# A change to a kernel

A Trainium2 kernel in raw Bass. Each change is traced through the code before it is run; then its result is given, and at the end why.

## The inputs

From the reference program:

~~~python
kernel_name = 'mk_xattn_ffn_d1_seqx_r8_2a81ad'
~~~

The reference program's inputs, by name, type and shape:

~~~text
x: float32 [128, 64, 128]
ctx_1024: float32 [128, 64, 128]
L0_xattn_Wq: float32 [128, 128]
L0_xattn_bq: float32 [128]
L0_xattn_Wk: float32 [128, 128]
L0_xattn_bk: float32 [128]
L0_xattn_Wv: float32 [128, 128]
L0_xattn_bv: float32 [128]
L0_ffn_W_router: float32 [8, 128]
L0_ffn_b_router: float32 [8]
L0_ffn_experts_inter: float32 [8, 128, 512]
L0_ffn_experts_out: float32 [8, 512, 128]
~~~

## The kernel

This version passes the check below. Parts that the changes do not touch are left out, as marked.

~~~python
import concourse.bass as bass
from concourse import mybir
from contextlib import ExitStack
F32 = mybir.dt.float32
F32R = mybir.dt.float32r
BF16 = mybir.dt.bfloat16
I32 = mybir.dt.int32
U32 = mybir.dt.uint32
ALU = mybir.AluOpType
ACT = mybir.ActivationFunctionType
AX = mybir.AxisListType
P = 128
BATCHES, SEQ, D = 128, 64, 128
HEADS, HD = 16, 8
EXPERTS, INNER, TOP_K = 8, 512, 2
TOKENS = BATCHES * SEQ
CAPACITY = -(-TOKENS * 5 // (EXPERTS * 4))
TILES = TOKENS // P
G = 4
CHUNKS = TILES // G
TOK = G * P
SLOTS = EXPERTS * CAPACITY
SLOT_TILES = CAPACITY // P
ROW_GATE, ROW_TOKEN, ROW = D, D + EXPERTS, D + EXPERTS + 1
NO_SLOT = 16384.0
LN_EPS, L2_EPS = 1e-5, 1e-12
HEAD = 4
RING = 4
IT = INNER // P
DUO = 2 * G
DVE_PER_TURN = 58
PAIR = 2
GROUPS = SLOT_TILES // PAIR
PG = PAIR * P
GROUP_HEAD = 2
class Chunk:
    def __init__(self, it, k):
        self.it, self.k = it, k
    def back(self, n):
        k = self.k - n
        return Chunk(self.it + (k // RING), k % RING)
    @property
    def number(self):
        return self.it * RING + self.k
    @property
    def known(self):
        return isinstance(self.it, int)
    def valid(self):
        return not self.known or 0 <= self.number < CHUNKS
def done(chunk):
    return chunk.number + (1 + HEAD)
class Group:
    def __init__(self, i, j):
        self.i, self.j = i + j // (2 * GROUPS), j % (2 * GROUPS)
        self.par, self.g = self.j // GROUPS, self.j % GROUPS
        self.b = self.j % 2
        self.expert = self.i * 2 + self.par
    def next(self, n):
        return Group(self.i, self.j + n)
    def valid(self):
        return not isinstance(self.i, int) or 0 <= self.i < EXPERTS // 2
def group_done(group):
    return group.i * (2 * GROUPS) + (group.j + 1 + GROUP_HEAD)
# ... lines 64 to 74 left out
def duo_done(chunk):
    return chunk.it * (RING // 2) + (chunk.k // 2 + 1 + HEAD)
class Local:
    def __init__(self, engine, sem):
        self.engine, self.sem, self.count, self.base = engine, sem, 0, 0
    def add(self, instruction):
        instruction.then_inc(self.sem, 1)
        self.count += 1
    def wait(self, apart=None):
        self.engine.wait_ge(self.sem, self.base + self.count)
        if apart is not None:
            self.engine.sem_inc(apart, 1)
def steps(engine, step, local=None, per_turn=0):
    first = RING + 1
    turns = (CHUNKS - 1 - first) // RING
    for s in range(-1, first):
        step(Chunk(s // RING, s % RING))
    start = local.count if local else 0
    with engine.Fori(1, 1 + turns) as i:
        if local:
            local.base, local.count = (i - 1) * per_turn, start
        for k in range(1, 1 + RING):
            step(Chunk(i, k).back(0))
        if local:
            assert local.count - start == per_turn, (local.count - start, per_turn)
    if local:
        local.base, local.count = 0, start + turns * per_turn
    for s in range(first + turns * RING, CHUNKS + 4):
        step(Chunk(s // RING, s % RING))
def build(nc, x, ctx_t, wq_t, bq, wkv_t, bkv, wr_t, br, w_in, w_out, out, slots):
    with ExitStack() as stack:
        def sb(name, shape, dt=F32):
            return stack.enter_context(nc.sbuf_tensor(name, shape, dt))
        def sem(name):
            return stack.enter_context(nc.semaphore(name))
# ... lines 110 to 119 left out
        ident = sb("ident", [P, P])
        head_mask = sb("head_mask", [P, D])
        before = sb("before", [P, P], BF16)
        ones = sb("ones", [P, P], BF16)
        iota8 = sb("iota8", [P, EXPERTS])
# ... lines 125 to 131 left out
        xn = sb("xn", [P, 2, G, D])
        xnt = sb("xnt", [P, TOK])
        qt = sb("qt", [P, 2, TOK])
        kvb = sb("kvb", [P, 2, G, 2, D])
        sq = sb("sq", [P, G, 2, D])
        ss = sb("ss", [P, G, 2, HEADS])
        kv_norm = sb("kv_norm", [P, G, 2, HEADS])
        key_scale = sb("key_scale", [P, G, HEADS])
# ... lines 140 to 144 left out
        sd1 = sb("sd1", [P, G])
        sc1 = sb("sc1", [P, 2, 2, G])
        st2 = sb("st2", [P, 2, G, 6])
        mv2 = sb("mv2", [P, 2, G, 2])
        sd2 = sb("sd2", [P, G])
        sc2 = sb("sc2", [P, 2, 2, G])
        logit = sb("logit", [P, DUO, EXPERTS])
        best = sb("best", [P, DUO, 8])
        best_no = sb("best_no", [P, DUO, 8], U32)
        shifted = sb("shifted", [P, DUO, EXPERTS])
        expo = sb("expo", [P, DUO, EXPERTS])
        total = sb("total", [P, DUO])
        prob = sb("prob", [P, DUO, EXPERTS])
        chosen = sb("chosen", [P, DUO, TOP_K, EXPERTS])
        either = sb("either", [P, DUO, EXPERTS])
        gates = sb("gates", [P, DUO, EXPERTS])
        routed = sb("routed", [P, DUO, EXPERTS], BF16)
        in_chunk = sb("in_chunk", [P, EXPERTS])
        earlier = sb("earlier", [P, 2, EXPERTS], BF16)
        fits = sb("fits", [P, DUO, EXPERTS])
        place = sb("place", [P, DUO, EXPERTS])
        place_k = sb("place_k", [P, DUO, TOP_K, EXPERTS])
        place_f = sb("place_f", [P, DUO, TOP_K])
# ... lines 168 to 181 left out
        ps0, ps1, ps2, ps3 = [stack.enter_context(nc.psum_tensor(f"ps{i}", [P, 1024], F32)) for i in range(4)]
        ps_kv = ps0[:, :].rearrange("p (g a d) -> p g a d", g=G, a=2)
        ps_state = ps1[:, :].rearrange("p (h g d) -> p h g d", h=2, g=G)
        ps_t, ps_q = ps2[:, 0:512], ps2[:, 512:1024]
# ... lines 186 to 196 left out
        ln1_scaled, x_normed, x_turned, xnt_made = map(sem, ("ln1_scaled", "x_normed", "x_turned", "xnt_made"))
        kv_projected, q_projected, qt_made = map(sem, ("kv_projected", "q_projected", "qt_made"))
        v_made, kv_squared, kv_rooted, norms_ready, kn_made = map(
            sem, ("v_made", "kv_squared", "kv_rooted", "norms_ready", "kn_made"))
        bias_ready = sem("bias_ready")
        state_summed, state_made, attended, x1_made = map(
            sem, ("state_summed", "state_made", "attended", "x1_made"))
        ln1_var, ln1_root, ln2_var, ln2_root, ln2_scaled = map(
            sem, ("ln1_var", "ln1_root", "ln2_var", "ln2_root", "ln2_scaled"))
        rows_normed, rows_turned, x2t_made, logits_ready = map(
            sem, ("rows_normed", "rows_turned", "x2t_made", "logits_ready"))
        shift_ready, exp_ready, routed_ready, rank_ready, place_ready = map(
            sem, ("shift_ready", "exp_ready", "routed_ready", "rank_ready", "place_ready"))
        rank_read = sem("rank_read")
        dve_order = sem("dve_order")
# ... lines 212 to 223 left out
        def head_start(engine, *sems):
            for s in sems:
                engine.sem_inc(s, HEAD)
        def group_head_start(engine, *sems):
            for s in sems:
                engine.sem_inc(s, GROUP_HEAD)
# ... lines 230 to 245 left out
            def store(c):
                if not c.valid():
                    return
                sp.wait_ge(x1_made, done(c))
                dst = out_c[c.number] if c.known else \
                    out_c[bass.ds(c.number, 1)].rearrange("c p g d -> (c p) g d")
                sp.dma_start(dst, x1[:, c.k % 2]).then_inc(x1_stored[c.k % 2], 16)
            def fill(c):
                if not c.valid():
                    return
                if not (c.known and c.number < RING):
                    sp.wait_ge(rows_sent[c.k], (c.it + 1) * (G * TOP_K * 16))
                    sp.sem_inc(waits_apart, 1)
                sp.wait_ge(rows_normed, done(c))
                sp.dma_start(rows[:, c.k, :, 0:D], xn2[:, c.k]).then_inc(rows_filled[c.k], 16)
            def step(s):
                load(s.back(-2))
                store(s.back(1))
                if s.k % 2 == 0:
                    fill(s.back(4))
                    fill(s.back(3))
                if s.known and s.number == 0:
                    sp.wait_ge(consts_made, 2)
                    sp.dma_start(out[TOKENS:TOKENS + P, :], empty_row[:, 0:D]).then_inc(dummies_stored, 16)
                    for par in range(2):
                        load_weights(0, par)
# ... lines 272 to 280 left out
            def load_slots(i, par):
                e = i * 2 + par
                src = slots_e[e] if isinstance(e, int) else \
                    slots_e[bass.ds(e, 1)].rearrange("e p j r -> (e p) j r")
                sp.dma_start(xg[:, par], src).then_inc(xg_loaded[par], 16)
# ... lines 286 to 338 left out
            def step(s):
                if s.k % 2 == 0 or not s.back(4).valid():
                    return
                pool.wait_ge(place_ready, duo_done(s.back(5)))
                for h in (5, 4):
                    pool.wait_ge(rows_filled[s.back(h).k], s.back(h).it * 16 + 32)
                pool.sem_inc(waits_apart, 1)
                for j in range(DUO * TOP_K):
                    c = s.back(5 - j // (G * TOP_K))
                    pool.indirect_dma_start(
                        slots[:, :], bass.IndirectOffsetOnAxis(
                            ap=place_no[:, c.k // 2, j:j + 1], axis=0),
                        rows[:, c.k, j // TOP_K % G, :], None, bounds_check=SLOTS - 1, oob_is_err=False,
                    ).then_inc(rows_sent[c.k], 16)
# ... lines 353 to 374 left out
        def _(act):
# ... lines 376 to 379 left out
            def root1(c):
                if not c.valid():
                    return
                act.wait_ge(ln1_var, done(c))
                if not (c.known and c.number < 1):
                    act.wait_ge(ln1_scaled, done(c.back(1)))
                act.activation(sd1[:, :], mv1[:, c.k % 2, :, 1], ACT.Sqrt, bias=eps_sb[:, :]).then_inc(ln1_root, 1)
            def norm1(c):
                if not c.valid():
                    return
                act.wait_ge(ln1_scaled, done(c))
                if not (c.known and c.number < 2):
                    act.wait_ge(x_turned, done(c.back(2)))
                for g in range(G):
                    ins = act.activation(xn[:, c.k % 2, g, :], x_sb[:, c.k, g, :], ACT.Identity,
                                         scale=sc1[:, c.k % 2, 0, g:g + 1], bias=sc1[:, c.k % 2, 1, g:g + 1])
                ins.then_inc(x_normed, 1)
            def step(s):
                n, l = s.back(-1), s.back(2)
                if s.valid():
                    act.wait_ge(x_turned, done(s))
                    if not (s.known and s.number < 1):
                        act.wait_ge(q_projected, done(s.back(1)))
                    act.copy(xnt[:, :], ps_t).then_inc(xnt_made, 1)
                if l.valid():
                    act.wait_ge(ln2_var, done(l))
                    if not (l.known and l.number < 1):
                        act.wait_ge(ln2_scaled, done(l.back(1)))
                    act.activation(sd2[:, :], mv2[:, l.k % 2, :, 1], ACT.Sqrt, bias=eps_sb[:, :]).then_inc(ln2_root, 1)
                root1(n)
                if l.valid():
                    act.wait_ge(ln2_scaled, done(l))
                    if not (l.known and l.number < RING):
                        act.wait_ge(rows_filled[l.k], l.it * 16 + 16)
                    for g in range(G):
                        ins = act.activation(xn2[:, l.k, g, :], x1[:, l.k % 2, g, :], ACT.Identity,
                                             scale=sc2[:, l.k % 2, 0, g:g + 1], bias=sc2[:, l.k % 2, 1, g:g + 1])
                    ins.then_inc(rows_normed, 1)
                if s.k % 2 == 0 and s.back(4).valid():
                    act.wait_ge(shift_ready, duo_done(s.back(4)))
                    act.activation(expo[:, :, :], shifted[:, :, :], ACT.Exp).then_inc(exp_ready, 1)
                if s.valid():
                    act.wait_ge(kv_projected, done(s))
                    if not (s.known and s.number < 1):
                        act.wait_ge(norms_ready, done(s.back(1)))
                    act.activation(sq[:, :, :, :], ps_kv, ACT.Square).then_inc(kv_squared, 1)
                    if not (s.known and s.number < 2):
                        act.wait_ge(state_summed, done(s.back(2)))
                    act.copy(kvb[:, s.k % 2, :, 1, :], ps_kv[:, :, 1, :]).then_inc(v_made, 1)
                norm1(n)
                if s.valid():
                    act.wait_ge(norms_ready, done(s))
                    act.activation(kv_norm[:, :, :, :], ss[:, :, :, :], ACT.Sqrt).then_inc(kv_rooted, 1)
                    act.wait_ge(q_projected, done(s))
                    if not (s.known and s.number < 2):
                        act.wait_ge(attended, done(s.back(2)))
                    act.activation(qt[:, s.k % 2, :], ps_q, ACT.Identity, bias=bq_sb[:, :]).then_inc(qt_made, 1)
                if l.valid():
                    act.wait_ge(rows_turned, done(l))
                    if not (l.known and l.number < 1):
                        act.wait_ge(logits_ready, done(l.back(1)))
                    act.copy(x2t[:, :], ps_t).then_inc(x2t_made, 1)
            steps(act, step)
            group_head_start(act, xgt_high, hid_high, y_made)
            def high_parts(e, par, i):
                act.wait_ge(weights_loaded[par], i * 32 + 32)
                act.wait_ge(experts_added, e + 1)
                act.copy(wi_hi[:, par, :], wi_sb[:, par, :])
                act.copy(wo_hi[:, par, :], wo_sb[:, par, :]).then_inc(weights_high, 1)
            def b_step(n):
                if n.valid():
                    act.wait_ge(up_done, group_done(n))
                    act.wait_ge(down_done, group_done(n.next(-2)))
                    act.activation(hid_hi[:, n.b, :], [ps0, ps1][n.b][:, :], ACT.Relu).then_inc(hid_high, 1)
                t = n.next(1)
                if t.valid():
                    if t.g == 0:
                        high_parts(t.expert, t.par, t.i)
                    act.wait_ge(group_turned, group_done(t))
                    act.wait_ge(up_done, group_done(t.next(-2)))
                    act.copy(xgt_hi[:, t.b, :], ps2[:, 512 * t.b:512 * t.b + PG]).then_inc(xgt_high, 1)
                y = n.next(-1)
                if y.valid():
                    if y.g == 0:
                        act.wait_ge(gates_made, y.expert + 1)
                        act.wait_ge(experts_added, y.expert + 1)
                    act.wait_ge(down_done, group_done(y))
                    for t in range(PAIR):
                        j = y.g * PAIR + t
                        ins = act.activation(y_sb[:, y.par, j, :], ps3[:, 512 * y.b + P * t:512 * y.b + P * (t + 1)],
                                             ACT.Copy, scale=gate[:, y.par, j:j + 1])
                    ins.then_inc(y_made, 1)
            group_steps(b_step)(act)
        @block.vector
        def _(dve):
# ... lines 475 to 481 left out
            for r in range(3):
# ... lines 483 to 489 left out
                if r < 2:
                    order.add(dve.tensor_tensor(bkv_rest[:, :], left[:, :], bkv_part[:, r, :], ALU.subtract))
                    order.wait()
                    left = bkv_rest
            order.wait()
            dve.tensor_copy(bkv_rows[:, :], bkv_rows[:, :]).then_inc(bias_ready, 1)
            def spread(scalars):
                return scalars.broadcast_to([P, DUO, EXPERTS])
            def step(s):
# ... lines 499 to 506 left out
                if gating:
                    dve.wait_ge(logits_ready, done(s.back(3)))
                    order.add(dve.tensor_tensor(logit[:, :, :], ps_logit, spread(br_sb[:, None, :]), ALU.add))
                if n.valid():
                    order.wait(waits_apart)
                    for g in range(G):
                        ins = dve.bn_aggr(mv1[:, n.k % 2, g, :], st1[:, n.k % 2, g, :])
                    ins.then_inc(ln1_var, 1)
                if gating:
                    order.wait(waits_apart)
                    for g in range(DUO):
                        ins = dve.max(best[:, g, :], logit[:, g, :])
                    order.add(ins)
                if l.valid():
                    dve.wait_ge(ln2_root, done(l))
                    order.add(dve.reciprocal(sc2[:, l.k % 2, 0, :], sd2[:, :]))
                if gating:
                    order.wait(waits_apart)
                    dve.tensor_tensor(shifted[:, :, :], logit[:, :, :], spread(best[:, :, 0:1]),
                                      ALU.subtract).then_inc(shift_ready, 1)
                    for g in range(DUO):
                        ins = dve.max_index(best_no[:, g, :], best[:, g, :], logit[:, g, :])
                    order.add(ins)
                elif l.valid():
                    order.wait()
                if l.valid():
                    dve.scalar_tensor_tensor(sc2[:, l.k % 2, 1, :], mv2[:, l.k % 2, :, 0], -1.0,
                                             sc2[:, l.k % 2, 0, :], ALU.mult, ALU.mult).then_inc(ln2_scaled, 1)
                if n.valid():
                    dve.wait_ge(ln1_root, done(n))
                    order.add(dve.reciprocal(sc1[:, n.k % 2, 0, :], sd1[:, :]))
                if n.valid():
                    order.wait()
                    dve.scalar_tensor_tensor(sc1[:, n.k % 2, 1, :], mv1[:, n.k % 2, :, 0], -1.0,
                                             sc1[:, n.k % 2, 0, :], ALU.mult, ALU.mult).then_inc(ln1_scaled, 1)
                if gating:
                    if not n.valid():
                        order.wait()
                    order.add(dve.tensor_tensor(
                        chosen[:, :, :, :], best_no[:, :, 0:TOP_K, None].broadcast_to([P, DUO, TOP_K, EXPERTS]),
                        iota8[:, None, None, :].broadcast_to([P, DUO, TOP_K, EXPERTS]), ALU.is_equal))
                    dve.wait_ge(exp_ready, duo_done(s.back(4)))
                    order.add(dve.tensor_reduce(total[:, :], expo[:, :, :], AX.X, ALU.add))
                    order.wait()
                    order.add(dve.tensor_tensor(either[:, :, :], chosen[:, :, 0, :], chosen[:, :, 1, :], ALU.add))
                    order.add(dve.reciprocal(total[:, :], total[:, :]))
                    order.wait()
                    order.add(dve.tensor_tensor(prob[:, :, :], expo[:, :, :], spread(total[:, :, None]), ALU.mult))
                    order.wait()
                    order.add(dve.tensor_tensor(gates[:, :, :], prob[:, :, :], either[:, :, :], ALU.mult))
                if placing:
                    dve.wait_ge(rank_ready, duo_done(s.back(5)))
                    order.add(dve.scalar_tensor_tensor(fits[:, :, :], ps_rank, float(CAPACITY), routed[:, :, :],
                                                       ALU.is_lt, ALU.mult))
                    order.add(dve.tensor_tensor(place[:, :, :], ps_rank, spread(slot_base[:, None, :]), ALU.add))
                    order.wait()
                    dve.tensor_tensor(place[:, :, :], place[:, :, :], fits[:, :, :], ALU.mult).then_inc(rank_read, 1)
                if a.valid():
                    dve.wait_ge(state_summed, done(a))
                    if not (a.known and a.number < 1):
                        dve.wait_ge(attended, done(a.back(1)))
                    dve.tensor_tensor(state[:, :, :, :].rearrange("p h g d -> p (h g) d"),
                                      ps_state.rearrange("p h g d -> p (h g) d"),
                                      head_mask[:, None, :].broadcast_to([P, 2 * G, D]),
                                      ALU.mult).then_inc(state_made, 1)
                if gating:
                    order.wait()
                    dve.tensor_scalar(routed[:, :, :], gates[:, :, :], 0.0, None, ALU.is_gt).then_inc(routed_ready, 1)
                if s.valid():
                    dve.wait_ge(kv_squared, done(s))
                    order.add(dve.tensor_reduce(ss[:, :, :, :],
                                                sq[:, :, :, :].rearrange("p g a (h i) -> p g a h i", i=HD),
                                                AX.X, ALU.add))
                if placing:
                    dve.wait_ge(rank_read, duo_done(s.back(5)))
                    order.add(dve.tensor_tensor(
                        place_k[:, :, :, :], chosen[:, :, :, :],
                        place[:, :, None, :].broadcast_to([P, DUO, TOP_K, EXPERTS]), ALU.mult))
                if s.valid():
                    order.wait()
                    dve.tensor_scalar(ss[:, :, :, :], ss[:, :, :, :], L2_EPS * L2_EPS, None,
                                      ALU.max).then_inc(norms_ready, 1)
                if gating:
                    dve.wait_ge(routed_ready, duo_done(s.back(4)))
                    order.add(dve.tensor_reduce(in_chunk[:, :], routed[:, :, :].rearrange("p g e -> p e g"),
                                                AX.X, ALU.add))
                    duo = s.back(4).k // 2
                    order.wait()
                    order.add(dve.tensor_tensor(earlier[:, 1 - duo, :], earlier[:, duo, :], in_chunk[:, :], ALU.add))
                if placing:
                    for h in range(2):
                        c = s.back(5 - h)
                        if not (c.known and c.number < RING):
                            dve.wait_ge(rows_sent[c.k], (c.it + 1) * (G * TOP_K * 16))
                        dve.tensor_copy(rows[:, c.k, :, ROW_GATE:ROW_TOKEN], gates[:, G * h:G * (h + 1), :])
                        tiles = token_no[:, c.number * G:c.number * G + G] if c.known else \
                            token_no[:, bass.ds(c.number * G, G)]
                        dve.tensor_copy(rows[:, c.k, :, ROW_TOKEN].bitcast(I32), tiles)
                    if not s.valid():
                        order.wait()
                    order.add(dve.tensor_reduce(place_f[:, :, :], place_k[:, :, :, :], AX.X, ALU.add))
                if s.valid():
                    dve.wait_ge(kv_rooted, done(s))
                    order.add(dve.tensor_tensor(key_scale[:, :, :], kv_norm[:, :, 0, :], kv_norm[:, :, 1, :], ALU.mult))
                if placing:
                    order.wait()
                    dve.tensor_scalar(place_no[:, s.back(5).k // 2, :], place_f[:, :, :].rearrange("p g k -> p (g k)"),
                                      NO_SLOT, None, ALU.add).then_inc(place_ready, 1)
                if s.valid():
                    order.wait()
                    order.add(dve.reciprocal(key_scale[:, :, :], key_scale[:, :, :]))
                    order.wait()
                    if not (s.known and s.number < 2):
                        dve.wait_ge(state_summed, done(s.back(2)))
                    dve.tensor_tensor(kvb[:, s.k % 2, :, 0, :].rearrange("p g (h i) -> p g h i", i=HD),
                                      ps_kv[:, :, 0, :].rearrange("p g (h i) -> p g h i", i=HD),
                                      key_scale[:, :, :, None].broadcast_to([P, G, HEADS, HD]),
                                      ALU.mult).then_inc(kn_made, 1)
                if a.valid():
                    dve.wait_ge(attended, done(a))
                    if not (a.known and a.number < 2):
                        dve.wait_ge(x1_stored[a.k % 2], (a.it * RING + a.k - a.k % 2) * 8)
                        dve.wait_ge(rows_normed, done(a.back(2)))
                    dve.tensor_tensor(x1[:, a.k % 2], x_sb[:, a.k], ps_o, ALU.add).then_inc(x1_made, 1)
                    dve.wait_ge(x1_made, done(a))
                    for g in range(G):
                        ins = dve.bn_stats(st2[:, a.k % 2, g, :], x1[:, a.k % 2, g, :])
                    order.add(ins)
                    order.wait(waits_apart)
                    for g in range(G):
                        ins = dve.bn_aggr(mv2[:, a.k % 2, g, :], st2[:, a.k % 2, g, :])
                    ins.then_inc(ln2_var, 1)
            steps(dve, step, order, DVE_PER_TURN)
            group_head_start(dve, xgt_low, hid_low)
            def low_parts(e, par):
                dve.wait_ge(weights_high, e + 1)
                dve.tensor_tensor(wi_lo[:, par, :], wi_sb[:, par, :], wi_hi[:, par, :].bitcast(F32), ALU.subtract)
                dve.tensor_tensor(wo_lo[:, par, :], wo_sb[:, par, :], wo_hi[:, par, :].bitcast(F32),
                                  ALU.subtract).then_inc(weights_low, 1)
                column = ROW_GATE + e
                src = xg[:, par, :, column] if isinstance(column, int) else \
                    xg[:, par, :, bass.ds(column, 1)].rearrange("p j a -> p (j a)")
                dve.tensor_copy(gate[:, par, :], src).then_inc(gates_made, 1)
            def b_step(n):
                if n.valid():
                    dve.wait_ge(hid_high, group_done(n))
                    dve.wait_ge(down_done, group_done(n.next(-2)))
                    dve.scalar_tensor_tensor(hid_lo[:, n.b, :], [ps0, ps1][n.b][:, :], 0.0,
                                             hid_hi[:, n.b, :].bitcast(F32), ALU.max,
                                             ALU.subtract).then_inc(hid_low, 1)
                t = n.next(1)
                if t.valid():
                    if t.g == 0:
                        dve.wait_ge(xg_loaded[t.par], t.i * 16 + 16)
                        low_parts(t.expert, t.par)
                    dve.wait_ge(xgt_high, group_done(t))
                    dve.tensor_tensor(xgt_lo[:, t.b, :], ps2[:, 512 * t.b:512 * t.b + PG],
                                      xgt_hi[:, t.b, :].bitcast(F32), ALU.subtract).then_inc(xgt_low, 1)
            group_steps(b_step)(dve)
        @block.tensor
        def _(pe):
# ... lines 668 to 670 left out
            pe.wait_ge(small_loaded, 16 * 6)
            pe.wait_ge(bias_ready, 1)
            def step(s):
                if s.valid():
                    pe.wait_ge(x_normed, done(s))
                    if not (s.known and s.number < 3):
                        pe.wait_ge(x2t_made, done(s.back(3)))
                    for g in range(G):
                        ins = pe.transpose(ps_t[:, P * g:P * (g + 1)], xn[:, s.k % 2, g, :], ident[:, :])
                    ins.then_inc(x_turned, 1)
                    pe.wait_ge(ct_loaded[s.k], (s.it + 1) * 16)
                    if not (s.known and s.number < 1):
                        pe.wait_ge(kn_made, done(s.back(1)))
                    for g in range(G):
                        bank = ps0[:, 256 * g:256 * (g + 1)]
                        pe.matmul(bank, ct_sb[:, s.k, P * g:P * (g + 1)], wkv_sb[:, :], start=True, stop=False)
                        ins = pe.matmul(bank, ones[:, :], bkv_rows[:, :], start=False, stop=True)
                    ins.then_inc(kv_projected, 1)
                if s.k % 2 == 1 and s.back(4).valid():
                    r = s.back(5)
                    pe.wait_ge(routed_ready, duo_done(r))
                    pe.matmul(ps_rank, before[:, :], routed[:, :, :], start=True, stop=False)
                    for g in range(1, DUO):
                        pe.matmul(ps_rank[:, g:DUO, :], ones[:, :], routed[:, 0:DUO - g, :], start=False, stop=False)
                    pe.matmul(ps_rank, ones[:, :], earlier[:, r.k // 2, None, :].broadcast_to([P, DUO, EXPERTS]),
                              start=False, stop=True).then_inc(rank_ready, 1)
                a = s.back(1)
                if a.valid():
                    pe.wait_ge(kn_made, done(a))
                    pe.wait_ge(v_made, done(a))
                    if not (a.known and a.number < 1):
                        pe.wait_ge(state_made, done(a.back(1)))
                    for g in range(G):
                        for h in range(2):
                            half = slice(SEQ * h, SEQ * (h + 1))
                            ins = pe.matmul(ps_state[:, h, g, :], kvb[half, a.k % 2, g, 0, :], kvb[half, a.k % 2, g, 1, :],
                                            start=True, stop=True)
                    ins.then_inc(state_summed, 1)
                if s.valid():
                    pe.wait_ge(xnt_made, done(s))
                    if not (s.known and s.number < 1):
                        pe.wait_ge(qt_made, done(s.back(1)))
                    pe.matmul(ps_q, wq_sb[:, :], xnt[:, :], start=True, stop=True).then_inc(q_projected, 1)
                l = s.back(2)
                if l.valid():
                    pe.wait_ge(rows_normed, done(l))
                    if not (s.known and not s.valid()):
                        pe.wait_ge(xnt_made, done(s))
                    for g in range(G):
                        ins = pe.transpose(ps_t[:, P * g:P * (g + 1)], xn2[:, l.k, g, :], ident[:, :])
# ... lines 721 to 732 left out
                if l.valid():
                    pe.wait_ge(x2t_made, done(l))
                    if s.k % 2 == 0 and s.back(4).valid():
                        pe.wait_ge(shift_ready, duo_done(s.back(4)))
                    if s.k % 2 == 1 and s.back(4).valid():
                        pe.wait_ge(rank_read, duo_done(s.back(5)))
                    for g in range(G):
                        ins = pe.matmul(ps_logit[:, l.k % 2 * G + g, :], x2t[:, P * g:P * (g + 1)], wr_sb[:, :], start=True, stop=True)
                    ins.then_inc(logits_ready, 1)
            steps(pe, step)
            group_head_start(pe, group_turned, up_done, down_done)
            def b_step(n):
                if n.valid():
                    if n.g == 0:
                        pe.wait_ge(weights_low, n.expert + 1)
                    pe.wait_ge(xgt_low, group_done(n))
                    pe.wait_ge(hid_low, group_done(n.next(-2)))
                    for t in range(IT):
                        bank = [ps0, ps1][n.b][:, PG * t:PG * (t + 1)]
                        w_hi, w_lo = (w[:, n.par, P * t:P * (t + 1)] for w in (wi_hi, wi_lo))
                        pe.matmul(bank, w_hi, xgt_hi[:, n.b, :], start=True, stop=False)
                        pe.matmul(bank, w_hi, xgt_lo[:, n.b, :], start=False, stop=False)
                        ins = pe.matmul(bank, w_lo, xgt_hi[:, n.b, :], start=False, stop=True)
                    ins.then_inc(up_done, 1)
                t = n.next(1)
                if t.valid():
                    if t.g == 0:
                        pe.wait_ge(xg_loaded[t.par], t.i * 16 + 16)
                    pe.wait_ge(xgt_low, group_done(t.next(-2)))
                    for q in range(PAIR):
                        ins = pe.transpose(ps2[:, 512 * t.b + P * q:512 * t.b + P * (q + 1)],
                                           xg[:, t.par, t.g * PAIR + q, 0:D], ident[:, :])
                    ins.then_inc(group_turned, 1)
                m = n.next(-1)
                if m.valid():
                    pe.wait_ge(hid_low, group_done(m))
                    pe.wait_ge(y_made, group_done(m.next(-2)))
                    for q in range(PAIR):
                        bank = ps3[:, 512 * m.b + P * q:512 * m.b + P * (q + 1)]
                        for t in range(IT):
                            h_hi, h_lo = (h[:, m.b, PG * t + P * q:PG * t + P * (q + 1)] for h in (hid_hi, hid_lo))
                            w_hi, w_lo = (w[:, m.par, D * t:D * (t + 1)] for w in (wo_hi, wo_lo))
                            pe.matmul(bank, h_hi, w_hi, start=(t == 0), stop=False)
                            pe.matmul(bank, h_hi, w_lo, start=False, stop=False)
                            ins = pe.matmul(bank, h_lo, w_hi, start=False, stop=(t == IT - 1))
                    ins.then_inc(down_done, 1)
            group_steps(b_step)(pe)
def kernel(x, ctx_1024, L0_xattn_Wq, L0_xattn_bq, L0_xattn_Wk, L0_xattn_bk, L0_xattn_Wv, L0_xattn_bv,
# ... lines 781 to 798 left out
    drams = [nc.dram_tensor(name + "_dram", a.shape, F32, kind="ExternalInput").ap() for name, a in arrays.items()]
    out = nc.dram_tensor("out_dram", (TOKENS + P, D), F32, kind="ExternalOutput").ap()
    slots = nc.dram_tensor("slots_dram", (SLOTS, ROW), F32).ap()
# ... lines 802 to 805 left out
~~~

## The check

Each version is built for the chip and then run in the instruction-level simulator with its race detector on. The run must end, and the outputs must be finite and agree with the reference within bounds. A version can fail by a data race, a semaphore race, a deadlock, NaN or inf, wrong values, a read of memory that it has not written, or a refusal by the build. The simulator fills memory that was never written with NaN and refuses most reads of bytes that still belong to an earlier tile.

## Change 1, to the kernel above

~~~diff
--- before.py
+++ after.py
@@ -407,6 +407,11 @@
                         act.wait_ge(ln2_scaled, done(l.back(1)))
                     act.activation(sd2[:, :], mv2[:, l.k % 2, :, 1], ACT.Sqrt, bias=eps_sb[:, :]).then_inc(ln2_root, 1)
                 root1(n)
+                if s.valid():
+                    act.wait_ge(kv_projected, done(s))
+                    if not (s.known and s.number < 1):
+                        act.wait_ge(norms_ready, done(s.back(1)))
+                    act.activation(sq[:, :, :, :], ps_kv, ACT.Square).then_inc(kv_squared, 1)
                 if l.valid():
                     act.wait_ge(ln2_scaled, done(l))
                     if not (l.known and l.number < RING):
@@ -415,21 +420,12 @@
                         ins = act.activation(xn2[:, l.k, g, :], x1[:, l.k % 2, g, :], ACT.Identity,
                                              scale=sc2[:, l.k % 2, 0, g:g + 1], bias=sc2[:, l.k % 2, 1, g:g + 1])
                     ins.then_inc(rows_normed, 1)
-                if s.k % 2 == 0 and s.back(4).valid():
-                    act.wait_ge(shift_ready, duo_done(s.back(4)))
-                    act.activation(expo[:, :, :], shifted[:, :, :], ACT.Exp).then_inc(exp_ready, 1)
-                if s.valid():
-                    act.wait_ge(kv_projected, done(s))
-                    if not (s.known and s.number < 1):
-                        act.wait_ge(norms_ready, done(s.back(1)))
-                    act.activation(sq[:, :, :, :], ps_kv, ACT.Square).then_inc(kv_squared, 1)
+                if s.valid():
+                    act.wait_ge(norms_ready, done(s))
+                    act.activation(kv_norm[:, :, :, :], ss[:, :, :, :], ACT.Sqrt).then_inc(kv_rooted, 1)
                     if not (s.known and s.number < 2):
                         act.wait_ge(state_summed, done(s.back(2)))
                     act.copy(kvb[:, s.k % 2, :, 1, :], ps_kv[:, :, 1, :]).then_inc(v_made, 1)
-                norm1(n)
-                if s.valid():
-                    act.wait_ge(norms_ready, done(s))
-                    act.activation(kv_norm[:, :, :, :], ss[:, :, :, :], ACT.Sqrt).then_inc(kv_rooted, 1)
                     act.wait_ge(q_projected, done(s))
                     if not (s.known and s.number < 2):
                         act.wait_ge(attended, done(s.back(2)))
@@ -439,6 +435,10 @@
                     if not (l.known and l.number < 1):
                         act.wait_ge(logits_ready, done(l.back(1)))
                     act.copy(x2t[:, :], ps_t).then_inc(x2t_made, 1)
+                norm1(n)
+                if s.k % 2 == 0 and s.back(4).valid():
+                    act.wait_ge(shift_ready, duo_done(s.back(4)))
+                    act.activation(expo[:, :, :], shifted[:, :, :], ACT.Exp).then_inc(exp_ready, 1)
             steps(act, step)
             group_head_start(act, xgt_high, hid_high, y_made)
             def high_parts(e, par, i):
@@ -507,19 +507,27 @@
                 if gating:
                     dve.wait_ge(logits_ready, done(s.back(3)))
                     order.add(dve.tensor_tensor(logit[:, :, :], ps_logit, spread(br_sb[:, None, :]), ALU.add))
+                if l.valid():
+                    dve.wait_ge(ln2_root, done(l))
+                    order.add(dve.reciprocal(sc2[:, l.k % 2, 0, :], sd2[:, :]))
                 if n.valid():
                     order.wait(waits_apart)
                     for g in range(G):
                         ins = dve.bn_aggr(mv1[:, n.k % 2, g, :], st1[:, n.k % 2, g, :])
                     ins.then_inc(ln1_var, 1)
+                else:
+                    order.wait()
+                if l.valid():
+                    dve.scalar_tensor_tensor(sc2[:, l.k % 2, 1, :], mv2[:, l.k % 2, :, 0], -1.0,
+                                             sc2[:, l.k % 2, 0, :], ALU.mult, ALU.mult).then_inc(ln2_scaled, 1)
                 if gating:
                     order.wait(waits_apart)
                     for g in range(DUO):
                         ins = dve.max(best[:, g, :], logit[:, g, :])
                     order.add(ins)
-                if l.valid():
-                    dve.wait_ge(ln2_root, done(l))
-                    order.add(dve.reciprocal(sc2[:, l.k % 2, 0, :], sd2[:, :]))
+                if n.valid():
+                    dve.wait_ge(ln1_root, done(n))
+                    order.add(dve.reciprocal(sc1[:, n.k % 2, 0, :], sd1[:, :]))
                 if gating:
                     order.wait(waits_apart)
                     dve.tensor_tensor(shifted[:, :, :], logit[:, :, :], spread(best[:, :, 0:1]),
@@ -527,40 +535,26 @@
                     for g in range(DUO):
                         ins = dve.max_index(best_no[:, g, :], best[:, g, :], logit[:, g, :])
                     order.add(ins)
-                elif l.valid():
-                    order.wait()
-                if l.valid():
-                    dve.scalar_tensor_tensor(sc2[:, l.k % 2, 1, :], mv2[:, l.k % 2, :, 0], -1.0,
-                                             sc2[:, l.k % 2, 0, :], ALU.mult, ALU.mult).then_inc(ln2_scaled, 1)
+                elif n.valid():
+                    order.wait()
                 if n.valid():
-                    dve.wait_ge(ln1_root, done(n))
-                    order.add(dve.reciprocal(sc1[:, n.k % 2, 0, :], sd1[:, :]))
-                if n.valid():
-                    order.wait()
                     dve.scalar_tensor_tensor(sc1[:, n.k % 2, 1, :], mv1[:, n.k % 2, :, 0], -1.0,
                                              sc1[:, n.k % 2, 0, :], ALU.mult, ALU.mult).then_inc(ln1_scaled, 1)
-                if gating:
-                    if not n.valid():
-                        order.wait()
-                    order.add(dve.tensor_tensor(
-                        chosen[:, :, :, :], best_no[:, :, 0:TOP_K, None].broadcast_to([P, DUO, TOP_K, EXPERTS]),
-                        iota8[:, None, None, :].broadcast_to([P, DUO, TOP_K, EXPERTS]), ALU.is_equal))
-                    dve.wait_ge(exp_ready, duo_done(s.back(4)))
-                    order.add(dve.tensor_reduce(total[:, :], expo[:, :, :], AX.X, ALU.add))
-                    order.wait()
-                    order.add(dve.tensor_tensor(either[:, :, :], chosen[:, :, 0, :], chosen[:, :, 1, :], ALU.add))
-                    order.add(dve.reciprocal(total[:, :], total[:, :]))
-                    order.wait()
-                    order.add(dve.tensor_tensor(prob[:, :, :], expo[:, :, :], spread(total[:, :, None]), ALU.mult))
-                    order.wait()
-                    order.add(dve.tensor_tensor(gates[:, :, :], prob[:, :, :], either[:, :, :], ALU.mult))
+                if s.valid():
+                    dve.wait_ge(kv_squared, done(s))
+                    order.add(dve.tensor_reduce(ss[:, :, :, :],
+                                                sq[:, :, :, :].rearrange("p g a (h i) -> p g a h i", i=HD),
+                                                AX.X, ALU.add))
                 if placing:
                     dve.wait_ge(rank_ready, duo_done(s.back(5)))
                     order.add(dve.scalar_tensor_tensor(fits[:, :, :], ps_rank, float(CAPACITY), routed[:, :, :],
                                                        ALU.is_lt, ALU.mult))
+                if s.valid():
+                    order.wait()
+                    dve.tensor_scalar(ss[:, :, :, :], ss[:, :, :, :], L2_EPS * L2_EPS, None,
+                                      ALU.max).then_inc(norms_ready, 1)
+                if placing:
                     order.add(dve.tensor_tensor(place[:, :, :], ps_rank, spread(slot_base[:, None, :]), ALU.add))
-                    order.wait()
-                    dve.tensor_tensor(place[:, :, :], place[:, :, :], fits[:, :, :], ALU.mult).then_inc(rank_read, 1)
                 if a.valid():
                     dve.wait_ge(state_summed, done(a))
                     if not (a.known and a.number < 1):
@@ -569,14 +563,12 @@
                                       ps_state.rearrange("p h g d -> p (h g) d"),
                                       head_mask[:, None, :].broadcast_to([P, 2 * G, D]),
                                       ALU.mult).then_inc(state_made, 1)
-                if gating:
-                    order.wait()
-                    dve.tensor_scalar(routed[:, :, :], gates[:, :, :], 0.0, None, ALU.is_gt).then_inc(routed_ready, 1)
-                if s.valid():
-                    dve.wait_ge(kv_squared, done(s))
-                    order.add(dve.tensor_reduce(ss[:, :, :, :],
-                                                sq[:, :, :, :].rearrange("p g a (h i) -> p g a h i", i=HD),
-                                                AX.X, ALU.add))
+                if placing:
+                    order.wait()
+                    dve.tensor_tensor(place[:, :, :], place[:, :, :], fits[:, :, :], ALU.mult).then_inc(rank_read, 1)
+                if s.valid():
+                    dve.wait_ge(kv_rooted, done(s))
+                    order.add(dve.tensor_tensor(key_scale[:, :, :], kv_norm[:, :, 0, :], kv_norm[:, :, 1, :], ALU.mult))
                 if placing:
                     dve.wait_ge(rank_read, duo_done(s.back(5)))
                     order.add(dve.tensor_tensor(
@@ -584,15 +576,19 @@
                         place[:, :, None, :].broadcast_to([P, DUO, TOP_K, EXPERTS]), ALU.mult))
                 if s.valid():
                     order.wait()
-                    dve.tensor_scalar(ss[:, :, :, :], ss[:, :, :, :], L2_EPS * L2_EPS, None,
-                                      ALU.max).then_inc(norms_ready, 1)
-                if gating:
-                    dve.wait_ge(routed_ready, duo_done(s.back(4)))
-                    order.add(dve.tensor_reduce(in_chunk[:, :], routed[:, :, :].rearrange("p g e -> p e g"),
-                                                AX.X, ALU.add))
-                    duo = s.back(4).k // 2
-                    order.wait()
-                    order.add(dve.tensor_tensor(earlier[:, 1 - duo, :], earlier[:, duo, :], in_chunk[:, :], ALU.add))
+                    order.add(dve.reciprocal(key_scale[:, :, :], key_scale[:, :, :]))
+                if placing:
+                    if not s.valid():
+                        order.wait()
+                    order.add(dve.tensor_reduce(place_f[:, :, :], place_k[:, :, :, :], AX.X, ALU.add))
+                if s.valid():
+                    order.wait()
+                    if not (s.known and s.number < 2):
+                        dve.wait_ge(state_summed, done(s.back(2)))
+                    dve.tensor_tensor(kvb[:, s.k % 2, :, 0, :].rearrange("p g (h i) -> p g h i", i=HD),
+                                      ps_kv[:, :, 0, :].rearrange("p g (h i) -> p g h i", i=HD),
+                                      key_scale[:, :, :, None].broadcast_to([P, G, HEADS, HD]),
+                                      ALU.mult).then_inc(kn_made, 1)
                 if placing:
                     for h in range(2):
                         c = s.back(5 - h)
@@ -604,38 +600,48 @@
                         dve.tensor_copy(rows[:, c.k, :, ROW_TOKEN].bitcast(I32), tiles)
                     if not s.valid():
                         order.wait()
-                    order.add(dve.tensor_reduce(place_f[:, :, :], place_k[:, :, :, :], AX.X, ALU.add))
-                if s.valid():
-                    dve.wait_ge(kv_rooted, done(s))
-                    order.add(dve.tensor_tensor(key_scale[:, :, :], kv_norm[:, :, 0, :], kv_norm[:, :, 1, :], ALU.mult))
-                if placing:
-                    order.wait()
                     dve.tensor_scalar(place_no[:, s.back(5).k // 2, :], place_f[:, :, :].rearrange("p g k -> p (g k)"),
                                       NO_SLOT, None, ALU.add).then_inc(place_ready, 1)
-                if s.valid():
-                    order.wait()
-                    order.add(dve.reciprocal(key_scale[:, :, :], key_scale[:, :, :]))
-                    order.wait()
-                    if not (s.known and s.number < 2):
-                        dve.wait_ge(state_summed, done(s.back(2)))
-                    dve.tensor_tensor(kvb[:, s.k % 2, :, 0, :].rearrange("p g (h i) -> p g h i", i=HD),
-                                      ps_kv[:, :, 0, :].rearrange("p g (h i) -> p g h i", i=HD),
-                                      key_scale[:, :, :, None].broadcast_to([P, G, HEADS, HD]),
-                                      ALU.mult).then_inc(kn_made, 1)
                 if a.valid():
                     dve.wait_ge(attended, done(a))
                     if not (a.known and a.number < 2):
                         dve.wait_ge(x1_stored[a.k % 2], (a.it * RING + a.k - a.k % 2) * 8)
                         dve.wait_ge(rows_normed, done(a.back(2)))
                     dve.tensor_tensor(x1[:, a.k % 2], x_sb[:, a.k], ps_o, ALU.add).then_inc(x1_made, 1)
+                if gating:
+                    order.wait()
+                    order.add(dve.tensor_tensor(
+                        chosen[:, :, :, :], best_no[:, :, 0:TOP_K, None].broadcast_to([P, DUO, TOP_K, EXPERTS]),
+                        iota8[:, None, None, :].broadcast_to([P, DUO, TOP_K, EXPERTS]), ALU.is_equal))
+                if a.valid():
                     dve.wait_ge(x1_made, done(a))
                     for g in range(G):
                         ins = dve.bn_stats(st2[:, a.k % 2, g, :], x1[:, a.k % 2, g, :])
                     order.add(ins)
+                if gating:
+                    dve.wait_ge(exp_ready, duo_done(s.back(4)))
+                    order.add(dve.tensor_reduce(total[:, :], expo[:, :, :], AX.X, ALU.add))
+                if a.valid():
                     order.wait(waits_apart)
                     for g in range(G):
                         ins = dve.bn_aggr(mv2[:, a.k % 2, g, :], st2[:, a.k % 2, g, :])
                     ins.then_inc(ln2_var, 1)
+                if gating:
+                    order.wait()
+                    order.add(dve.reciprocal(total[:, :], total[:, :]))
+                    order.add(dve.tensor_tensor(either[:, :, :], chosen[:, :, 0, :], chosen[:, :, 1, :], ALU.add))
+                    order.wait()
+                    order.add(dve.tensor_tensor(prob[:, :, :], expo[:, :, :], spread(total[:, :, None]), ALU.mult))
+                    order.wait()
+                    order.add(dve.tensor_tensor(gates[:, :, :], prob[:, :, :], either[:, :, :], ALU.mult))
+                    order.wait()
+                    dve.tensor_scalar(routed[:, :, :], gates[:, :, :], 0.0, None, ALU.is_gt).then_inc(routed_ready, 1)
+                    dve.wait_ge(routed_ready, duo_done(s.back(4)))
+                    order.add(dve.tensor_reduce(in_chunk[:, :], routed[:, :, :].rearrange("p g e -> p e g"),
+                                                AX.X, ALU.add))
+                    duo = s.back(4).k // 2
+                    order.wait()
+                    order.add(dve.tensor_tensor(earlier[:, 1 - duo, :], earlier[:, duo, :], in_chunk[:, :], ALU.add))
             steps(dve, step, order, DVE_PER_TURN)
             group_head_start(dve, xgt_low, hid_low)
             def low_parts(e, par):
@@ -671,21 +677,28 @@
             pe.wait_ge(small_loaded, 16 * 6)
             pe.wait_ge(bias_ready, 1)
             def step(s):
-                if s.valid():
-                    pe.wait_ge(x_normed, done(s))
-                    if not (s.known and s.number < 3):
-                        pe.wait_ge(x2t_made, done(s.back(3)))
-                    for g in range(G):
-                        ins = pe.transpose(ps_t[:, P * g:P * (g + 1)], xn[:, s.k % 2, g, :], ident[:, :])
-                    ins.then_inc(x_turned, 1)
+                n, a, l = s.back(-1), s.back(1), s.back(2)
+                if s.valid():
                     pe.wait_ge(ct_loaded[s.k], (s.it + 1) * 16)
                     if not (s.known and s.number < 1):
                         pe.wait_ge(kn_made, done(s.back(1)))
+                        pe.wait_ge(v_made, done(s.back(1)))
                     for g in range(G):
                         bank = ps0[:, 256 * g:256 * (g + 1)]
                         pe.matmul(bank, ct_sb[:, s.k, P * g:P * (g + 1)], wkv_sb[:, :], start=True, stop=False)
                         ins = pe.matmul(bank, ones[:, :], bkv_rows[:, :], start=False, stop=True)
                     ins.then_inc(kv_projected, 1)
+                if a.valid():
+                    pe.wait_ge(kn_made, done(a))
+                    pe.wait_ge(v_made, done(a))
+                    if not (a.known and a.number < 1):
+                        pe.wait_ge(state_made, done(a.back(1)))
+                    for g in range(G):
+                        for h in range(2):
+                            half = slice(SEQ * h, SEQ * (h + 1))
+                            ins = pe.matmul(ps_state[:, h, g, :], kvb[half, a.k % 2, g, 0, :], kvb[half, a.k % 2, g, 1, :],
+                                            start=True, stop=True)
+                    ins.then_inc(state_summed, 1)
                 if s.k % 2 == 1 and s.back(4).valid():
                     r = s.back(5)
                     pe.wait_ge(routed_ready, duo_done(r))
@@ -694,24 +707,11 @@
                         pe.matmul(ps_rank[:, g:DUO, :], ones[:, :], routed[:, 0:DUO - g, :], start=False, stop=False)
                     pe.matmul(ps_rank, ones[:, :], earlier[:, r.k // 2, None, :].broadcast_to([P, DUO, EXPERTS]),
                               start=False, stop=True).then_inc(rank_ready, 1)
-                a = s.back(1)
-                if a.valid():
-                    pe.wait_ge(kn_made, done(a))
-                    pe.wait_ge(v_made, done(a))
-                    if not (a.known and a.number < 1):
-                        pe.wait_ge(state_made, done(a.back(1)))
-                    for g in range(G):
-                        for h in range(2):
-                            half = slice(SEQ * h, SEQ * (h + 1))
-                            ins = pe.matmul(ps_state[:, h, g, :], kvb[half, a.k % 2, g, 0, :], kvb[half, a.k % 2, g, 1, :],
-                                            start=True, stop=True)
-                    ins.then_inc(state_summed, 1)
                 if s.valid():
                     pe.wait_ge(xnt_made, done(s))
                     if not (s.known and s.number < 1):
                         pe.wait_ge(qt_made, done(s.back(1)))
                     pe.matmul(ps_q, wq_sb[:, :], xnt[:, :], start=True, stop=True).then_inc(q_projected, 1)
-                l = s.back(2)
                 if l.valid():
                     pe.wait_ge(rows_normed, done(l))
                     if not (s.known and not s.valid()):
@@ -739,6 +739,15 @@
                     for g in range(G):
                         ins = pe.matmul(ps_logit[:, l.k % 2 * G + g, :], x2t[:, P * g:P * (g + 1)], wr_sb[:, :], start=True, stop=True)
                     ins.then_inc(logits_ready, 1)
+                if n.valid():
+                    pe.wait_ge(x_normed, done(n))
+                    if l.valid():
+                        pe.wait_ge(x2t_made, done(l))
+                    elif s.valid():
+                        pe.wait_ge(xnt_made, done(s))
+                    for g in range(G):
+                        ins = pe.transpose(ps_t[:, P * g:P * (g + 1)], xn[:, n.k % 2, g, :], ident[:, :])
+                    ins.then_inc(x_turned, 1)
             steps(pe, step)
             group_head_start(pe, group_turned, up_done, down_done)
             def b_step(n):
~~~

### Trace

**Step 1. The hunks, in order.**
- ACT: `Square` of `ps_kv` moves ahead of `rows_normed`. `kv_norm` Sqrt (`kv_rooted`) moves ahead of the `kvb` V copy (`v_made`). `norm1(n)` and `Exp` go last.
- DVE front: the `sc2` reciprocal and `ln2_scaled` move earlier, and the `sc1` reciprocal moves before `shifted`.
- DVE middle: the `ss` reduce and `norms_ready` come earlier, `place` is split around `state`, and `key_scale`, `kn_made` and `place_f` move earlier.
- DVE end: `chosen`, `total`, `either`, `prob`, `gates`, `routed`, `in_chunk` and `earlier` move behind `x1_made`.
- PE: the transposes of `xn` move from chunk s at the head to chunk n = s+1 at the tail. KV projection is first, with an added wait on `v_made`. State precedes rank.

**Step 2. Does the turn count still equal 58?** The moved adds are, for gating: logit, max, max_index, chosen, total, either, reciprocal, prob, gates, in_chunk, earlier (11 before and after). For placing: fits, place, place_k, place_f (4 and 4). For s: ss, key_scale and its reciprocal (3 and 3). l has 1, printed n has 1, a has 1 in both. No add was gained or lost, so the assertion on `DVE_PER_TURN` holds; hidden adds are unchanged.

**Step 3. PE transposes a chunk ahead.** At s=-1, n=0: PE waits `x_normed` for chunk 0, which ACT gives in `norm1(n)` at its own s=-1. At s=0, ACT waits `x_turned` of 0, already issued. PE at the tail of s=0 takes n=1 and waits `xnt_made` of 0 through the `elif`. At s=10: n=11, l=8; the tail waits `x2t_made` of 8. The `xnt` copy of 10 stands earlier on ACT's strict FIFO, and the transposes of l already waited for it. `ps_t` is therefore free. At s=63, n=64 is invalid and nothing is issued. `xn[:, n.k % 2]` is guarded by `x_turned` of n-2, from PE step s-2. This place is sound.

**Step 4. Is there a cycle in an even step, s=8?** PE kv(8) needs `kn_made`/`v_made` of 7, from step 7. ACT Square(8) needs that and `norms_ready` of 7. DVE needs logits of 5 (PE step 7), `ln2_root` of 6 and `ln1_root` of 9; ACT issues both roots before Square, and DVE has given `ln1_var` before asking for `ln1_root`. `ln2_scaled` of 6 precedes ACT's row normalization. State(7) on PE needs only `state_made` of 6. `exp_ready` comes at ACT's tail, behind x2t(6), needing rows turned on PE, and behind `norm1(9)`, needing `ln1_scaled` given earlier. DVE asks for it after `x1_made`, so PE's logits wait on `shift_ready` is already met. Nothing circles. The attention lines are partly left out; their printed consumer is `attended`.

**Step 5. The odd step, s=9.** PE rank waits `routed_ready` of the duo 4,5, given by DVE at the end of step 8. DVE waits `rank_ready` after `kv_squared` of 9; PE has projected kv(9) and summed state(8) before rank. `rank_read` follows `state_made` of 8, which needs `state_summed` of 8 and `attended` of 7. PE logits(7) wait for `rank_read`, after attention in program order. No cycle here.

**Step 6. Same-engine reads on DVE.** `sc2` reciprocal: the n wait or the new `else: order.wait()` precedes its reader. `sc1` reciprocal: the gating wait or `elif n.valid()` does. `place` and `fits`: the `order.wait()` after state does. `place_k`: the s wait, or `if not s.valid()`, precedes `place_f`. `best_no` is covered before `chosen`; `total` by the wait before `bn_aggr`, and again by the next `order.wait()`. `either` and the reciprocal have one before `prob`. `place_k` at an odd step reads the `chosen` written in the preceding even step, which later waits cover. None of these is exposed.

**Step 7. Buffers shared by ACT and DVE.** `sq` is rewritten only after `norms_ready` of s-1. `ss(s)` follows `kv_rooted` of s-1. `expo` is read by `prob` before the next `shift_ready`, with order waits between. `shifted` is rewritten after `exp_ready` of the duo before. `sc1`'s old reader, `norm1(n-2)`, precedes `root1(n)` on ACT's strict FIFO, and DVE waits for `ln1_root`. These all have an order.

**Step 8. Who reads `ps_kv`, and in which order now?** ACT's new sequence is `act.activation(kv_norm..., ACT.Sqrt).then_inc(kv_rooted, 1)`, a wait on `state_summed` of s-2, then `act.copy(kvb[:, s.k % 2, :, 1, :], ps_kv[:, :, 1, :]).then_inc(v_made, 1)`. DVE waits `kv_rooted`, computes `key_scale` and its reciprocal, then reads `ps_kv[:, :, 0, :]` and increments `kn_made`.
`ps_kv` is `ps0` as (g a d), 4·2·128 fp32. Each g fills 1 KiB, with a=0 its first 512 bytes and a=1 the rest. Bank 0 holds g=0,1 and bank 1 holds g=2,3. Both reads touch both banks, on all 128 partitions.
Before the change, the V copy stood ahead of the Sqrt on ACT, so `kv_rooted` implied it was complete. Is there another edge? DVE waits on no `v_made`. Its `state_summed` wait is for s-2 and says nothing of V(s). ACT has no wait on `kn_made` before the copy. The added `pe.wait_ge(v_made, done(s.back(1)))` orders only PE's next overwrite. No edge joins the two reads.

**Step 9. Does read against read count?** The bytes are disjoint and both only read. But the Trainium skill's PSUM page says ScalarE and VectorE must not access one bank × quadrant together, names ScalarE-read with VectorE-read as measured to raise `PSUM_COLLISION`, and says disjoint columns do not help. For chunk 0, ACT starts a 512-element copy right after Sqrt: about 172+512 cycles at 1.2 GHz, near 570 ns. DVE does two 64-element operations, then its 512-element read, which can start inside that window. The overlap is likely in time as well as unordered. Whether the detector applies the rule to two reads is not visible in the printed lines.

**Step 10. Weighing.** Counts, cycles, `ps_t` reuse and DVE's own order hold. The one fault is the lost order between V's copy and K's scaled read in both banks of `ps0`, met at chunk 0 and every chunk after. Values in a plain model would stay right and nothing hangs, so the forecast is a PSUM bank conflict reported as a data race. The remaining doubt is whether read pairs are checked.

Verdict before the run: it fails with a data race (chance of passing: 35 in 100).

### Result

The version failed with a data race.

~~~text
PsumBankConflict: PSUM bank conflict (core 0): DVE READ(ps0) and the earlier Activation READ(ps0) both use PSUM bank 0, partitions 0-31, and nothing orders them: the earlier instruction is Activation instruction #10 and engine DVE is only synchronized with Activation instructions through #9.
Prior Instruction I-831 : ACT TensorCopy out=[dt.float32@kvb_set+128:[[2048, 128], [256, 4], [1, 128]]] in=[dt.float32@ps0_set+128:[[1024, 128], [256, 4], [1, 128]]]  update:S[v_made]++1
Current Instruction I-1609 : DVE TensorTensor wait:S[dve_order]>=16 out=[dt.float32@kvb_set:[[2048, 128], [256, 4], [1, 128]]] in=[dt.float32@ps0_set:[[1024, 128], [256, 4], [1, 128]], dt.float32@key_scale_set:[[64, 128], [1, 64], [0, 8]]] op=AluOpType.mult  update:S[kn_made]++1
~~~

## Trying a fix

Step 8 found this fault. I-831 is ACT's V copy, Activation instruction #10, which increments `v_made`. I-1609 is DVE's K read, which increments `kn_made`. The `kv_rooted` wait reaches only the Sqrt, #9. DVE needs its own wait on `v_made`, which keeps the early Sqrt.

~~~diff
--- before.py
+++ after.py
@@ -586,4 +586,5 @@
                     if not (s.known and s.number < 2):
                         dve.wait_ge(state_summed, done(s.back(2)))
+                    dve.wait_ge(v_made, done(s))
                     dve.tensor_tensor(kvb[:, s.k % 2, :, 0, :].rearrange("p g (h i) -> p g h i", i=HD),
                                       ps_kv[:, :, 0, :].rearrange("p g (h i) -> p g h i", i=HD),
~~~

The wait covers the V copy of the same chunk, so both banks of `ps0` pass from ACT to DVE in order. It adds no cycle: the copy needs only the Sqrt that DVE already awaits and `state_summed` of s-2, which DVE also awaits. No `order.add` is gained, so 58 stands. What remains is a second conflict that this first report hid, perhaps in the left-out attention lines; the other printed orders hold. Chance of passing: 86 in 100.

The patched version passed the check.

The run confirms that the added wait clears the conflict and that no second fault appears; the patched version was not run on a chip. It cures the fault by ordering the two reads. It gives up only their overlap, which the rule forbids, and keeps the early Sqrt. Restoring ACT's V copy ahead of the Sqrt would also order them, but would undo that part of the change; it was not run.

## Why change 1 failed

The rule, in the message and in the Trainium skill's PSUM page, is that ScalarE and VectorE may not be in one bank × quadrant together, two reads and disjoint columns included. In the passing kernel the V copy stood before the Sqrt, so `kv_rooted` covered it. A chip would be harmed wherever the reads overlap: that page reports error 1004 and mostly wrong data for colliding readers.

The trace in hindsight. The forecast was right. Step 8 decided it: "DVE waits on no `v_made`", with both reads in both banks of `ps0`.

Step 3 is false at "At s=63, n=64 is invalid": TILES is 64, so CHUNKS is 64/4 = 16. The first invalid n is 16, at s=15, and the last step is s=19. The conclusion on the tail stands.

Step 4 is false at "State(7) on PE needs only `state_made` of 6": it also waits `kn_made` and `v_made` of 7, which kv(8) has already waited for.

The result settles step 9's doubt: the detector checks read against read. Step 4 leaned on attention lines partly left out. The patched version's pass bears out step 10's count of one fault, as far as this check sees.

To carry over. When a change moves one engine's PSUM read behind the increment that another engine waits on, check whether that wait alone ordered the two engines in the same bank and quadrant. Two reads of disjoint columns still need an order.
